# A change to a kernel

A Trainium2 kernel in raw Bass. Each change is traced through the code before it is run; then its result is given, and at the end why.

## The inputs

From the reference program:

~~~python
kernel_name = 'mk_macaron_d1_jaxref_r8_585781'
_drawn_inputs = setup_inputs
def setup_inputs(seed: int=0):
    np.random.seed(seed)
    _w = jnp.asarray
    def _L0_attn_setup():
        import jax, jax.numpy as jnp
        import numpy as np
        B, T, C = (2, 256, 256)
        NH, NKV = (16, 4)
        HD = C // NH
        def _rope(x):
            D = x.shape[-1]
            t = x.shape[-2]
            inv_freq = 1.0 / 10000.0 ** (jnp.arange(0, D, 2, dtype=jnp.float32) / D)
            freqs = jnp.arange(t, dtype=jnp.float32)[:, None] * inv_freq[None, :]
            emb = jnp.concatenate([freqs, freqs], axis=-1)
            cos, sin = (jnp.cos(emb), jnp.sin(emb))
            x1, x2 = (x[..., :D // 2], x[..., D // 2:])
            rotated = jnp.concatenate([-x2, x1], axis=-1)
            return x * cos + rotated * sin
        key = jax.random.key(seed)
        ks = jax.random.split(key, 5)
        w = lambda k, shape: jax.random.normal(k, shape, jnp.float32) * 0.02
        return {'x': jax.random.normal(ks[0], (B, T, C), jnp.float32), 'Wq': w(ks[1], (C, C)), 'Wk': w(ks[2], (C, NKV * HD)), 'Wv': w(ks[3], (C, NKV * HD)), 'Wproj': w(ks[4], (C, C))}
    _L0_attn_in = _L0_attn_setup()
    def _L0_ffn_setup():
        import jax, jax.numpy as jnp
        import numpy as np
        DIM = 256
        HID = 704
        ZERO_POINT = 128.0
        def _qlinear(x, wq, scale):
            W = (wq.astype(jnp.float32) - ZERO_POINT) * scale[:, None]
            return jnp.einsum('bsd,hd->bsh', x, W)
        key = jax.random.key(seed)
        ks = jax.random.split(key, 7)
        B, S = (4, 256)
        sg = jax.random.uniform(ks[1], (HID,)) * (0.02 / np.sqrt(DIM)) + 0.0001
        su = jax.random.uniform(ks[3], (HID,)) * (0.02 / np.sqrt(DIM)) + 0.0001
        sd = jax.random.uniform(ks[5], (DIM,)) * (0.02 / np.sqrt(HID)) + 0.0001
        return {'x': jax.random.normal(ks[0], (B, S, DIM), dtype=jnp.float32), 'wq_gate': jax.random.randint(ks[2], (HID, DIM), 0, 32, dtype=jnp.int32), 's_gate': sg, 'wq_up': jax.random.randint(ks[4], (HID, DIM), 0, 32, dtype=jnp.int32), 's_up': su, 'wq_down': jax.random.randint(ks[6], (DIM, HID), 0, 32, dtype=jnp.int32), 's_down': sd}
    _L0_ffn_in = _L0_ffn_setup()
    _d = {'L0_attn_x': _L0_attn_in['x'], 'L0_attn_Wq': _L0_attn_in['Wq'], 'L0_attn_Wk': _L0_attn_in['Wk'], 'L0_attn_Wv': _L0_attn_in['Wv'], 'L0_attn_Wproj': _L0_attn_in['Wproj'], 'L0_ffn_wq_gate': _L0_ffn_in['wq_gate'], 'L0_ffn_s_gate': _L0_ffn_in['s_gate'], 'L0_ffn_wq_up': _L0_ffn_in['wq_up'], 'L0_ffn_s_up': _L0_ffn_in['s_up'], 'L0_ffn_wq_down': _L0_ffn_in['wq_down'], 'L0_ffn_s_down': _L0_ffn_in['s_down']}
    _x0 = _d['L0_attn_x']
    _d['L0_attn_x'] = jax.random.normal(jax.random.fold_in(jax.random.key(seed), 1), (4, 512, 256), dtype=_x0.dtype)
    del _x0
    return _d
def setup_inputs(seed=0):
    import zlib
    import numpy as np
    out = dict(_drawn_inputs(seed))
    spreads = {}
    factors = {'L0_attn_Wq': 8.0,
     'L0_attn_Wk': 8.0,
     'L0_attn_Wv': 4.586,
     'L0_attn_Wproj': 4.811,
     'L0_ffn_s_gate': 8.0,
     'L0_ffn_s_up': 8.0,
     'L0_ffn_s_down': 8.0}
    for name, (base, spread) in spreads.items():
        noise = np.random.default_rng([zlib.crc32(name.encode()), seed]).standard_normal(out[name].shape)
        drawn = base * np.exp(spread * noise) if base else spread * noise
        out[name] = jnp.asarray(drawn.astype(out[name].dtype))
    for name, factor in factors.items():
        out[name] = (out[name] * factor).astype(out[name].dtype)
    return out
~~~

## The kernel

This version passes the check below. Parts that the changes do not touch are left out, as marked.

~~~python
from contextlib import ExitStack
import concourse.bass as bass
from concourse import mybir
F32 = mybir.dt.float32
F32R = mybir.dt.float32r
BF16 = mybir.dt.bfloat16
I32 = mybir.dt.int32
ACT = mybir.ActivationFunctionType
ALU = mybir.AluOpType
AX = mybir.AxisListType
P = 128
B, T, C = 4, 512, 256
HEADS, KV, HD = 16, 4, 16
HID = 704
NT = T // P
KC = C // P
FULL = HID // P
REST = HID - FULL * P
HT = FULL + 1
QKV = C + 2 * KV * HD
QK = C + KV * HD
ROT = HEADS + KV
ST = 64
UNITS_S = 12
UNITS_P = 10
VW = HD + 1
PASSES = 3
NEG = -3.0e38
EPS = 1e-5
def score_units():
    units = [(0, (0, 2)), (0, (1, 3)), (1, (0, 2)), (1, (1, 3))]
    return units + [(j, (h,)) for j in (2, 3) for h in range(4)]
def prob_units():
    return ([[(h, 0, 0)] for h in range(4)] + [[(h, 1, 0), (h, 3, 384)] for h in range(4)]
            + [[(h, 2, 0), (h + 2, 2, 256)] for h in range(2)])
def prob_place(h, kt, j):
    if kt == 0:
        return h, P * j
    if kt == 1:
        return 4 + h, P * (j - 1)
    if kt == 3:
        return 4 + h, 384
    return 8 + h % 2, 256 * (h // 2) + P * (j - 2)
def build(nc, x, wq, wk, wv, wproj, w_gate, s_gate, w_up, s_up, w_down, s_down, rope, out):
    with ExitStack() as ctx:
        def sb(name, shape, dt=F32):
            return ctx.enter_context(nc.sbuf_tensor(name, shape, dt))
        def sem(name):
            return ctx.enter_context(nc.semaphore(name))
        bank = [ctx.enter_context(nc.psum_tensor(f"bank{i}", [P, 512], F32)) for i in range(8)]
# ... lines 51 to 55 left out
        pv_bank, m_bank = bank[6], bank[7]
        X = sb("X", [P, B * NT, C])
# ... lines 58 to 70 left out
        ident = sb("ident", [P, P])
        ident_b = sb("ident_b", [P, P], BF16)
        causal_b = sb("causal_b", [P, P], BF16)
        pT = sb("pT", [P, 2, UNITS_P, 512])
# ... lines 75 to 96 left out
        hf = sb("hf", [P, 2, T])
# ... lines 98 to 100 left out
        def idle(buffer):
            return buffer[:, :, 0:ROT * HD].rearrange("p s (h d) -> p s h d", d=HD)
        rot_a, rot_b = idle(sg), idle(hf)
        rot = sb("rot", [P, 2, ROT, HD])
        qtok = sb("qtok", [P, NT, HEADS, ST])
        ktok = sb("ktok", [P, NT, KV, 2, ST])
        vtok = sb("vtok", [P, NT, KV, VW])
        qst = sb("qst", [P, HEADS // 2, T], F32R)
        kst = sb("kst", [P, KV, T], F32R)
        mneg = sb("mneg", [P, 2, NT, 4])
        mpart = sb("mpart", [P, 2, NT, 2, 2, 2])
        mT = hl[0:8, KC:KC + 2, :]
        rec = sb("rec", [P, 16])
        ytok = sb("ytok", [P, NT, C])
        yh, yl = hh[:, 0:KC, :], hl[:, 0:KC, :]
        x0_in, x_in, w_in, c_in = sem("x0_in"), sem("x_in"), sem("w_in"), sem("c_in")
        const = sem("const")
        const_b = sem("const_b")
        pads = sem("pads")
        wf_ready = sem("wf_ready")
        wT_ready, wTh_done, wTl_done = sem("wT_ready"), sem("wTh_done"), sem("wTl_done")
        w3h_done, w3l_done = sem("w3h_done"), sem("w3l_done")
        stats_done, mv_done, veps_done, rstd_done = (sem(n) for n in ("stats_done", "mv_done", "veps_done", "rstd_done"))
        xn_done, xT_ready, xh_done, xl_done = (sem(n) for n in ("xn_done", "xT_ready", "xh_done", "xl_done"))
        gate_ready, up_ready, silu_done = sem("gate_ready"), sem("up_ready"), sem("silu_done")
        h_done, hh_done, hl_done, down_done = (sem(n) for n in ("h_done", "hh_done", "hl_done", "down_done"))
        delta_done, x_done = sem("delta_done"), sem("x_done")
        qkv_ready, v_done, rot_ab, rot_done = (sem(n) for n in ("qkv_ready", "v_done", "rot_ab", "rot_done"))
        hi_done, lo_done = sem("hi_done"), sem("lo_done")
        stack_ready, stack_act, stack_dve = sem("stack_ready"), sem("stack_act"), sem("stack_dve")
        s_ready, smax_done = sem("s_ready"), sem("smax_done")
        mh_done, ml_done, mT_ready, mT_done = (sem(n) for n in ("mh_done", "ml_done", "mT_ready", "mT_done"))
        m_rows = [sem("m_rows0"), sem("m_rows1")]
        p_ready, exp_done, sel_done, pv_done = (sem(n) for n in ("p_ready", "exp_done", "sel_done", "pv_done"))
        rec_done, y_done = sem("rec_done"), sem("y_done")
        yT_ready, yh_done, yl_done, proj_ready = (sem(n) for n in ("yT_ready", "yh_done", "yl_done", "proj_ready"))
        stored = sem("stored")
        sum_done = sem("sum_done")
        dve_turn, pool_turn = sem("dve_turn"), sem("pool_turn")
        x_rows = x.rearrange("b (t p) c -> p (b t) c", p=P)
        out_rows = out.rearrange("b (t p) c -> p (b t) c", p=P)
        W_DMAS = 4 + 2 + 4 + 1
        C_DMAS = 5
        PRIMED = 1
        primed = dict(pe=[down_done, mT_ready, pv_done], dve=[h_done, x_done, yl_done, mT_done, y_done, ml_done],
                      act=[hi_done], pool=[hl_done, lo_done, rot_done])
        X_PER_CHUNK = 2
        def tiles(c, first, count):
            return bass.ds(c * NT + first, count)
        def loop(eng, body):
            with eng.Fori(0, B - 1) as c:
                body(c, c + 1)
            body(B - 1, 0)
        block = ctx.enter_context(nc.Block())
        @block.sync
        def _(sp):
            sp.dma_start(X[:, 0:NT, :], x_rows[:, 0:NT, :]).then_inc(x0_in, 16)
            sp.dma_start(wi[:, 0:FULL, :], w_gate[0:FULL * P, :].rearrange("(m p) c -> p m c", p=P)).then_inc(w_in, 16)
# ... lines 159 to 161 left out
            sp.dma_start(wdi[:, :, :], w_down.rearrange("(m p) h -> p m h", p=P)).then_inc(w_in, 16)
            sp.dma_start(sd_raw[:, :], s_down.rearrange("(a c) -> a c", a=1).to_broadcast([P, C])).then_inc(w_in, 16)
            with nc.allow_non_contiguous_dma("scales, one per hidden row"):
                sp.dma_start(s_gu[:, 0:FULL], s_gate[0:FULL * P].rearrange("(m p) -> p m", p=P)).then_inc(w_in, 16)
# ... lines 166 to 176 left out
            def batch(b):
                for g in range(KV):
                    sp.wait_ge(mT_done, PRIMED + KV * b + g + 1)
                    for half in range(2):
                        for pair in range(2):
                            row = ST * half + 3 * HD
                            src = 4 * half + 2 * pair
                            sp.dma_start(qst[row:row + 2, 2 * g + pair, :].bitcast(F32),
                                         mT[src:src + 2, g % 2, :].bitcast(F32)).then_inc(m_rows[g % 2], 16)
# ... lines 186 to 192 left out
        def _(pe):
            def split3(acc, ah, al, bh, bl, start, stop, check=False):
                pe.matmul(acc, ah, bh, start=start, stop=False, skip_group_check=check)
                pe.matmul(acc, ah, bl, start=False, stop=False, skip_group_check=check)
                return pe.matmul(acc, al, bh, start=False, stop=stop, skip_group_check=check)
            def transpose_weights():
                pe.wait_ge(const, 2)
                n = 0
                for k in range(KC):
                    for first in range(0, 2 * FULL + 1, 4):
# ... lines 203 to 206 left out
                        for m in range(width):
                            last = pe.transpose(gu_bank[n % 4][:, P * m:P * m + P],
                                                wf[:, first + m, P * k:P * k + P], ident[:, :])
                        last.then_inc(wT_ready, 1)
                        n += 1
                pe.wait_ge(wf_ready, 2)
# ... lines 213 to 221 left out
            def transpose_x(n):
                pe.wait_ge(xn_done, NT * n + NT)
                pe.wait_ge(xl_done, KC * n)
                for k in range(KC):
                    for t in range(NT):
                        last = pe.transpose(tr_bank[k][:, P * t:P * t + P], xn[:, t, P * k:P * k + P], ident[:, :])
                    last.then_inc(xT_ready, 1)
            def ffn(base, stage):
                def hidden(n, acc, m):
                    for k in range(KC):
                        cols = slice(P * m, P * m + P)
                        last = split3(acc, guh[:, k, cols], gul[:, k, cols], xh[:, k, :], xl[:, k, :],
                                      start=(k == 0), stop=(k == KC - 1))
                    return last
                def gate_up(n, i):
                    pe.wait_ge(h_done, PRIMED + HT * n + max(i - 1, 0))
                    if i < FULL:
                        hidden(n, gu_bank[2 * i % 4][:, :], i).then_inc(gate_ready, 1)
                        hidden(n, gu_bank[(2 * i + 1) % 4][:, :], FULL + 1 + i).then_inc(up_ready, 1)
                    else:
                        hidden(n, gu_bank[2 * i % 4][:, :], FULL).then_inc(gate_ready, 1)
                def down(n, kt):
                    pe.wait_ge(hl_done, PRIMED + HT * n + kt + 1)
                    rows = P if kt < FULL else REST
                    for t in range(NT):
                        cols = slice(P * t, P * t + P)
                        last = split3(down_bank[t // 2][:, C * (t % 2):C * (t % 2) + C],
                                      hh[0:rows, kt, cols], hl[0:rows, kt, cols], dh[0:rows, kt, :], dl[0:rows, kt, :],
                                      start=(kt == 0 and t % 2 == 0), stop=(kt == HT - 1), check=True)
                    last.then_inc(down_done, 1)
                def chunk(c, following):
                    n = c + base
                    pe.wait_ge(xl_done, KC * (c + stage * B) + KC)
                    gate_up(n, 0)
                    gate_up(n, 1)
                    gate_up(n, 2)
                    pe.wait_ge(x_done, PRIMED + X_PER_CHUNK * (c + stage * B))
                    down(n, 0)
                    gate_up(n, 3)
                    down(n, 1)
                    gate_up(n, 4)
                    down(n, 2)
                    gate_up(n, 5)
                    if following is not None:
                        transpose_x(c + stage * B + 1)
                    for kt in range(3, HT):
                        down(n, kt)
# ... lines 269 to 274 left out
            def attention():
                def qkv(b):
                    pe.wait_ge(xl_done, KC * (b + B) + KC)
                    pe.wait_ge(x_done, PRIMED + X_PER_CHUNK * (b + B))
                    pe.wait_ge(yl_done, PRIMED + KC * b)
                    for t in range(NT):
                        cols = slice(P * t, P * t + P)
                        for k in range(KC):
                            last = split3(bank[t][:, 0:QKV], xh[:, k, cols], xl[:, k, cols],
                                          w3h[:, k, :], w3l[:, k, :], start=(k == 0), stop=(k == KC - 1))
                        last.then_inc(qkv_ready, 1)
                def stacks(b):
                    for t in range(NT):
                        pe.wait_ge(lo_done, PRIMED + 2 * NT * b + 2 * t + 2)
                    pe.wait_ge(rot_ab, 3 * NT * (b + 1))
                    for j in range(12):
                        if j >= 4:
                            pe.wait_ge(stack_act if j % 2 == 0 else stack_dve, 6 * b + (j - 4) // 2 + 1)
                        for t in range(NT):
                            if j % 3 == 0:
# ... lines 295 to 298 left out
                            last = pe.transpose(bank[j % 4][:, P * t:P * t + P], src, ident[:, :])
                        last.then_inc(stack_ready, 1)
                def scores(b, g, i):
                    v = UNITS_S * g + i
                    if v == 0:
                        pe.wait_ge(stack_act, 6 * b + 6)
                        pe.wait_ge(stack_dve, 6 * b + 6)
                    if v >= 3:
                        pe.wait_ge(smax_done, KV * UNITS_S * b + v - 2)
                    acc = s_bank[v % 3]
                    j, heads = score_units()[i]
                    keys = P * (j + 1)
                    for a, h in enumerate(heads):
                        rows = slice(ST * (h % 2), ST * (h % 2) + ST)
                        pe.matmul(acc[:, keys * a:keys * a + keys],
                                  qst[rows, 2 * g + h // 2, P * j:P * j + P], kst[rows, g, 0:keys],
                                  start=(a == 0), stop=False, skip_group_check=True)
                    for a in range(len(heads)):
                        last = pe.matmul(acc[:, keys * (a + 1) - P:keys * (a + 1)], ident_b[:, :], causal_b[:, :],
                                         start=False, stop=(a == len(heads) - 1), skip_group_check=True)
                    last.then_inc(s_ready, 1)
                def maxima(b, g):
                    pe.wait_ge(ml_done, PRIMED + KV * b + g + 1)
                    pe.wait_ge(mT_done, PRIMED + KV * b + g)
                    for j in range(NT):
                        last = pe.transpose(m_bank[0:8, P * j:P * j + P],
                                            mpart[:, g % 2, j, :, :, :].rearrange("p a b c -> p (a b c)"), ident[:, :])
                    last.then_inc(mT_ready, 1)
                def shifted(b, g, i):
                    w = UNITS_P * g + i
                    if i == 0:
                        pe.wait_ge(m_rows[g % 2], 16 * PRIMED + 16 * 4 * (2 * b + g // 2 + 1))
                    if w >= 3:
                        pe.wait_ge(exp_done, KV * UNITS_P * b + w - 2)
                    blocks = prob_units()[i]
                    for a, (h, kt, col) in enumerate(blocks):
                        rows = slice(ST * (h % 2), ST * (h % 2) + ST)
                        n = T - P * kt
                        last = pe.matmul(p_bank[w % 3][:, col:col + n],
                                         kst[rows, g, P * kt:P * kt + P], qst[rows, 2 * g + h // 2, P * kt:T],
                                         start=(a == 0), stop=(a == len(blocks) - 1), skip_group_check=True)
                    last.then_inc(p_ready, 1)
                def values(b, g, h):
                    if h == 0:
                        pe.wait_ge(sel_done, 4 * (KV * b + g + 1))
                        pe.wait_ge(y_done, PRIMED + KV * b + g)
                    for j in range(NT):
                        at = VW * (NT * h + j)
                        for kt in range(j + 1):
                            u, col = prob_place(h, kt, j)
                            last = pe.matmul(pv_bank[:, at:at + VW], pT[:, g % 2, u, col:col + P], vtok[:, kt, g, :],
                                             start=(kt == 0), stop=(kt == j))
                    if h == 3:
                        last.then_inc(pv_done, 1)
                def project(b):
                    pe.wait_ge(y_done, PRIMED + KV * b + KV)
                    pe.wait_ge(smax_done, KV * UNITS_S * (b + 1))
                    for k in range(KC):
                        for t in range(NT):
                            last = pe.transpose(bank[k][:, P * t:P * t + P], ytok[:, t, P * k:P * k + P], ident[:, :])
                        last.then_inc(yT_ready, 1)
                    pe.wait_ge(yl_done, PRIMED + KC * b + KC)
                    for t in range(NT):
                        cols = slice(P * t, P * t + P)
                        for k in range(KC):
                            last = split3(bank[2 + t // 2][:, C * (t % 2):C * (t % 2) + C], yh[:, k, cols], yl[:, k, cols],
                                          wph[:, k, :], wpl[:, k, :], start=(k == 0), stop=(k == KC - 1))
                        if t % 2:
                            last.then_inc(proj_ready, 1)
                def batch(b, following):
                    qkv(b)
                    stacks(b)
                    for slot in range(KV + 3):
                        for i in range(UNITS_S):
                            if slot < KV:
                                scores(b, slot, i)
                            if i == 2 and 1 <= slot <= KV:
                                maxima(b, slot - 1)
                            if 0 <= slot - 2 < KV and i < UNITS_P:
                                shifted(b, slot - 2, i)
                            if 0 <= slot - 3 < KV and i % 3 == 2:
                                values(b, slot - 3, i // 3)
                    pe.wait_ge(exp_done, KV * UNITS_P * (b + 1))
                    transpose_x(b + B + 1)
                    project(b)
                pe.wait_ge(h_done, PRIMED + HT * B)
                pe.wait_ge(const_b, 3)
                pe.wait_ge(w3l_done, 2)
                pe.wait_ge(pads, 4)
                loop(pe, batch)
            for s in primed["pe"]:
                pe.sem_inc(s, PRIMED)
            transpose_weights()
            transpose_x(0)
            pe.wait_ge(wTl_done, 9)
            ffn(0, 0)
            attention()
            pe.wait_ge(yl_done, PRIMED + KC * B)
            pe.wait_ge(x_done, PRIMED + 2 * B * X_PER_CHUNK)
            ffn(B, 2)
        @block.vector
        def _(dve):
# ... lines 401 to 414 left out
            def normalize(n, c):
                dve.wait_ge(rstd_done, n + 1)
                dve.wait_ge(xT_ready, KC * n)
                for t in range(NT):
                    dve.tensor_scalar(xn[:, t, :], X[:, tiles(c, t, 1), :].rearrange("p a c -> p (a c)"),
                                      mean[:, t:t + 1], rstd[:, t:t + 1], ALU.subtract, ALU.mult).then_inc(xn_done, 1)
            def low_x(n):
                for k in range(KC):
                    dve.wait_ge(xh_done, KC * n + k + 1)
                    dve.tensor_tensor(xl[:, k, :], tr_bank[k][:, :], xh[:, k, :].bitcast(F32), ALU.subtract).then_inc(xl_done, 1)
            def prepare():
                dve.wait_ge(w_in, 16 * (W_DMAS - 1))
                dve.tensor_scalar(wf[:, :, :], wi[:, :, :], 128.0, None, ALU.subtract).then_inc(wf_ready, 1)
                dve.tensor_scalar(wdf[:, :, :], wdi[:, :, :], 128.0, None, ALU.subtract).then_inc(wf_ready, 1)
                dve.tensor_scalar(sd_half[:, :], sd_raw[:, :], 0.5, None, ALU.mult).then_inc(wf_ready, 1)
                dve.wait_ge(x0_in, 16)
                row_stats(0, 0)
# ... lines 432 to 452 left out
            def ffn(base, stage):
                def hidden(n, i):
                    rows = P if i < FULL else REST
                    dve.wait_ge(silu_done, HT * n + i + 1)
                    if i < FULL:
                        dve.wait_ge(up_ready, FULL * n + i + 1)
                    dve.wait_ge(hl_done, PRIMED + HT * n + max(i - 1, 0))
                    u, s = ((2 * i + 1) % 4, FULL + 1 + i) if i < FULL else (2 * i % 4, FULL)
                    dve.scalar_tensor_tensor(hf[0:rows, i % 2, :], gu_bank[u][0:rows, :], s_gu[0:rows, s:s + 1],
                                             sg[0:rows, i % 2, :], ALU.mult, ALU.mult).then_inc(h_done, 1)
                def add_down(n, c, done):
                    dve.wait_ge(down_done, PRIMED + HT * n + HT)
                    for p in range(2):
                        dve.wait_ge(x_done, PRIMED + done + p)
                        dve.tensor_tensor(delta[:, :, :], down_bank[p][:, :].rearrange("p (a c) -> p a c", a=2),
                                          sd_half[:, :].rearrange("p (a c) -> p a c", a=1).to_broadcast([P, 2, C]),
                                          ALU.mult).then_inc(delta_done, 1)
                        dve.wait_ge(delta_done, 2 * n + p + 1)
                        rows = X[:, tiles(c, 2 * p, 2), :]
                        dve.tensor_tensor(rows, rows, delta[:, :, :], ALU.add).then_inc(x_done, 1)
                def chunk(c, following):
                    n = c + base
                    nx = c + stage * B + 1
                    hidden(n, 0)
                    if following is not None:
                        row_stats(nx, following)
                    hidden(n, 1)
                    hidden(n, 2)
                    if following is not None:
                        normalize(nx, following)
                    for i in range(3, HT):
                        hidden(n, i)
                    if following is not None:
                        low_x(nx)
                    add_down(n, c, X_PER_CHUNK * (c + stage * B))
# ... lines 488 to 493 left out
            def attention():
                def rotary(b, t):
                    s = t % 2
                    qk = bank[t][:, 0:QK].rearrange("p (h d) -> p h d", d=HD)
                    dve.wait_ge(v_done, NT * b + t + 1)
                    dve.wait_ge(rot_done, PRIMED + NT * b + max(t - 1, 0))
                    def table(which, a, z):
                        return cs[:, t, which, a:z].rearrange("p (a d) -> p a d", a=1).to_broadcast([P, ROT, z - a])
                    half = HD // 2
                    dve.tensor_tensor(rot_a[:, s, :, :], qk, table(0, 0, HD), ALU.mult).then_inc(rot_ab, 1)
                    dve.tensor_tensor(rot_b[:, s, :, 0:half], qk[:, :, half:HD], table(1, 0, half), ALU.mult).then_inc(rot_ab, 1)
                    dve.tensor_tensor(rot_b[:, s, :, half:HD], qk[:, :, 0:half], table(1, half, HD), ALU.mult).then_inc(rot_ab, 1)
                def copy_stack(b, j):
                    dve.wait_ge(stack_ready, 12 * b + j + 1)
                    dst = kst[:, j // 3, :] if j % 3 == 0 else qst[:, 2 * (j // 3) + j % 3 - 1, :]
                    dve.tensor_copy(dst, bank[j % 4][:, :]).then_inc(stack_dve, 1)
                def row_max(b, g, i):
                    v = UNITS_S * g + i
                    j, heads = score_units()[i]
                    keys = P * (j + 1)
                    if i == 0:
                        dve.wait_ge(ml_done, PRIMED + KV * b + max(g - 1, 0))
                    dve.wait_ge(s_ready, KV * UNITS_S * b + v + 1)
                    dst = mneg[:, g % 2, j, heads[0]:heads[-1] + 1:2] if len(heads) == 2 else \
                        mneg[:, g % 2, j, heads[0]:heads[0] + 1]
                    dve.tensor_reduce(dst, s_bank[v % 3][:, 0:keys * len(heads)].rearrange("p (a k) -> p a k", k=keys),
                                      AX.X, ALU.max, negate=True).then_inc(smax_done, 1)
                def split_max(b, g):
                    dve.wait_ge(smax_done, KV * UNITS_S * b + UNITS_S * (g + 1))
                    dve.wait_ge(mT_ready, PRIMED + KV * b + max(g - 1, 0))
                    src = mneg[:, g % 2, :, :].rearrange("p j (pair half) -> p j half pair", half=2)
                    for half in range(2):
                        dve.tensor_copy(mpart[:, g % 2, :, half, :, 0].bitcast(F32R), src[:, :, half, :]).then_inc(mh_done, 1)
                    for half in range(2):
                        dve.wait_ge(mh_done, 2 * KV * b + 2 * g + 1 + half)
                        last = dve.tensor_tensor(mpart[:, g % 2, :, half, :, 1], src[:, :, half, :],
                                                 mpart[:, g % 2, :, half, :, 0], ALU.subtract)
                    last.then_inc(ml_done, 1)
                def copy_max(b, g):
                    dve.wait_ge(mT_ready, PRIMED + KV * b + g + 1)
                    dve.wait_ge(m_rows[g % 2], 16 * PRIMED + 16 * 4 * (2 * b + g // 2))
                    dve.tensor_copy(mT[:, g % 2, :], m_bank[0:8, :]).then_inc(mT_done, 1)
                def heads_out(b, g):
                    dve.wait_ge(pv_done, PRIMED + KV * b + g + 1)
                    dve.wait_ge(y_done, PRIMED + KV * b + g)
                    pv = pv_bank[:, 0:VW * 16].rearrange("p (h j d) -> p h j d", h=4, j=NT)
                    dve.reciprocal(rec[:, :], pv_bank[:, HD:VW * 16:VW]).then_inc(rec_done, 1)
                    dve.wait_ge(rec_done, KV * b + g + 1)
                    inv = rec[:, :].rearrange("p (h j a) -> p h j a", h=4, a=1).to_broadcast([P, 4, NT, HD])
                    dst = ytok[:, :, 64 * g:64 * g + 64].rearrange("p j (h d) -> p h j d", h=4)
                    dve.tensor_tensor(dst, pv[:, :, :, 0:HD], inv, ALU.mult).then_inc(y_done, 1)
                def batch(b, following):
                    n = b + B + 1
                    for t in range(NT):
                        rotary(b, t)
                    for j in range(1, 12, 2):
                        copy_stack(b, j)
                    for slot in range(KV + 4):
                        for i in range(UNITS_S):
                            if slot < KV:
                                row_max(b, slot, i)
                            if i == 3 and 0 <= slot - 4 < KV:
                                heads_out(b, slot - 4)
                            if i == 5 and 1 <= slot <= KV:
                                copy_max(b, slot - 1)
                        if slot < KV:
                            split_max(b, slot)
                        if slot == 4:
                            row_stats(n, following)
                        if slot == 5:
                            normalize(n, following)
                    low_x(n)
                    for k in range(KC):
                        dve.wait_ge(yh_done, KC * b + k + 1)
                        dve.tensor_tensor(yl[:, k, :], bank[k][:, :], yh[:, k, :].bitcast(F32), ALU.subtract).then_inc(yl_done, 1)
                    for p in range(2):
                        dve.wait_ge(proj_ready, 2 * b + p + 1)
                        rows = X[:, tiles(b, 2 * p, 2), :]
                        dve.tensor_tensor(rows, bank[2 + p][:, :].rearrange("p (a c) -> p a c", a=2), rows,
                                          ALU.add).then_inc(x_done, 1)
# ... lines 574 to 585 left out
        def _(act):
            def high_x(n):
                for k in range(KC):
                    act.wait_ge(xT_ready, KC * n + k + 1)
                    act.activation(xh[:, k, :], tr_bank[k][:, :], ACT.Copy).then_inc(xh_done, 1)
            def prepare():
                n = 0
                for k in range(KC):
                    for first in range(0, 2 * FULL + 1, 4):
                        a, b = P * first, min(P * (first + 4), 2 * HID)
                        act.wait_ge(wT_ready, n + 1)
                        act.activation(guh[:, k, a:b], gu_bank[n % 4][:, 0:b - a], ACT.Copy).then_inc(wTh_done, 1)
                        n += 1
                for kt in range(0, HT, 2):
                    act.wait_ge(wT_ready, n + 1)
                    if kt + 1 < FULL:
                        act.activation(dh[:, kt:kt + 2, :].rearrange("p a c -> p (a c)"), gu_bank[n % 4][:, :],
                                       ACT.Copy).then_inc(wTh_done, 1)
                    else:
                        act.activation(dh[:, kt, :], gu_bank[n % 4][:, 0:C], ACT.Copy).then_inc(w3h_done, 1)
                        act.activation(dh[0:REST, kt + 1, :], gu_bank[n % 4][0:REST, C:2 * C], ACT.Copy).then_inc(w3h_done, 1)
                        act.wait_ge(w3h_done, 2)
                        act.wait_ge(const, 5)
                        act.activation(ez[:, :], neg_half[:, 0:1], ACT.Copy).then_inc(wTh_done, 1)
                    n += 1
                high_x(0)
                act.wait_ge(c_in, 16 * C_DMAS)
                act.activation(w3h[:, :, :], w3[:, :, :], ACT.Copy).then_inc(w3h_done, 1)
                act.activation(wph[:, :, :], wp[:, :, :], ACT.Copy).then_inc(w3h_done, 1)
            def ffn(base, stage):
                def silu(n, i):
                    rows = slice(0, P) if i < FULL else slice(REST, P)
                    m = i if i < FULL else FULL
                    act.wait_ge(gate_ready, HT * n + i + 1)
                    act.wait_ge(h_done, PRIMED + HT * n + max(i - 1, 0))
                    act.activation(sg[0:P - rows.start, i % 2, :], gu_bank[2 * i % 4][rows, :], ACT.Silu,
                                   scale=s_gu[rows, m:m + 1]).then_inc(silu_done, 1)
                def high_h(n, i):
                    rows = P if i < FULL else REST
                    act.wait_ge(h_done, PRIMED + HT * n + i + 1)
                    if i == 0:
                        act.wait_ge(down_done, PRIMED + HT * n)
                    act.activation(hh[0:rows, i, :], hf[0:rows, i % 2, :], ACT.Copy).then_inc(hh_done, 1)
                def chunk(c, following):
                    n = c + base
                    silu(n, 0)
                    for i in range(1, HT):
                        silu(n, i)
                        high_h(n, i - 1)
                    high_h(n, HT - 1)
                    if following is not None:
                        high_x(c + stage * B + 1)
                if stage == 0:
                    loop(act, chunk)
                else:
                    with act.Fori(0, B - 1) as c:
                        chunk(c, c + 1)
                    chunk(B - 1, None)
            def attention():
                def batch(b, following):
                    for t in range(NT):
                        act.wait_ge(qkv_ready, NT * b + t + 1)
                        act.activation(vtok[:, t, :, 0:HD], bank[t][:, QK:QKV].rearrange("p (g d) -> p g d", d=HD),
                                       ACT.Copy).then_inc(v_done, 1)
                    for t in range(NT):
                        s = t % 2
                        act.wait_ge(rot_done, PRIMED + NT * b + t + 1)
                        q = rot[:, s, 0:HEADS, :].rearrange("p h (a d) -> p h a d", a=1).to_broadcast([P, HEADS, 2, HD])
                        qd = qtok[:, t, :, :].rearrange("p h (a d) -> p h a d", a=4)[:, :, 0::2, :][:, :, 0:2, :]
                        for a in (0, 2):
                            act.activation(qtok[:, t, :, HD * a:HD * a + HD].bitcast(F32R), rot[:, s, 0:HEADS, :],
                                           ACT.Copy).then_inc(hi_done, 1)
                        for half in range(2):
                            for a in range(2):
                                act.activation(ktok[:, t, :, half, HD * a:HD * a + HD].bitcast(F32R), rot[:, s, HEADS:, :],
                                               ACT.Copy).then_inc(hi_done, 1)
                    for j in range(0, 12, 2):
                        act.wait_ge(stack_ready, 12 * b + j + 1)
                        dst = kst[:, j // 3, :] if j % 3 == 0 else qst[:, 2 * (j // 3) + j % 3 - 1, :]
                        act.activation(dst, bank[j % 4][:, :], ACT.Copy).then_inc(stack_act, 1)
                    for g in range(KV):
                        for i in range(UNITS_P):
                            w = UNITS_P * g + i
                            act.wait_ge(p_ready, KV * UNITS_P * b + w + 1)
                            if i == 0:
                                act.wait_ge(pv_done, PRIMED + KV * b + max(g - 1, 0))
                            act.activation(pT[:, g % 2, i, :], p_bank[w % 3][:, :], ACT.Exp,
                                           scale=float(HD) ** -0.5).then_inc(exp_done, 1)
                    high_x(b + B + 1)
                    for k in range(KC):
                        act.wait_ge(yT_ready, KC * b + k + 1)
                        act.activation(yh[:, k, :], bank[k][:, :], ACT.Copy).then_inc(yh_done, 1)
                loop(act, batch)
            ez = sg[:, 0, 0:1]
            for s in primed["act"]:
                act.sem_inc(s, PRIMED)
            prepare()
            ffn(0, 0)
            attention()
            ffn(B, 2)
        @block.gpsimd
        def _(pool):
            def constants():
                pool.memset(ident[:, :], 1.0).then_inc(const, 1)
                pool.wait_ge(const, 1)
                pool.affine_select(out=ident[:, :], in_=ident[:, :], compare_op=ALU.is_equal, fill=0.0, base=0,
                                   pattern=[[1, P]], channel_multiplier=-1).then_inc(const, 1)
                pool.memset(neg_half[:, :], -0.5).then_inc(const, 1)
                pool.memset(inv_c[:, :], 1.0 / C).then_inc(const, 1)
                pool.memset(eps[:, :], EPS).then_inc(const, 1)
                pool.memset(causal_b[:, :], 0.0).then_inc(const_b, 1)
                pool.wait_ge(const, 2)
                pool.tensor_copy(ident_b[:, :], ident[:, :]).then_inc(const_b, 1)
                pool.wait_ge(const_b, 1)
                pool.affine_select(out=causal_b[:, :], in_=causal_b[:, :], compare_op=ALU.is_ge, fill=NEG, base=0,
                                   pattern=[[-1, P]], channel_multiplier=1).then_inc(const_b, 1)
            def padding():
                pool.memset(qtok[:, :, :, 3 * HD:], 0.0).then_inc(pads, 1)
                pool.memset(ktok[:, :, :, :, 3 * HD + 2:], 0.0).then_inc(pads, 1)
                pool.memset(ktok[:, :, :, :, 3 * HD:3 * HD + 2], 1.0).then_inc(pads, 1)
                pool.memset(vtok[:, :, :, HD:VW], 1.0).then_inc(pads, 1)
            def deviation(n):
                pool.wait_ge(mv_done, NT * n + NT)
                pool.wait_ge(xn_done, NT * n)
                pool.wait_ge(sum_done, 2 * n + 2)
                pool.tensor_tensor(mean[:, :], row_sum[:, :], inv_c[:, :], ALU.mult).then_inc(veps_done, 1)
                pool.tensor_tensor(veps[:, :], mv[:, :, 1], eps[:, :], ALU.add).then_inc(veps_done, 1)
                pool.wait_ge(veps_done, 2 * n + 2)
                pool.tensor_tensor(rstd[:, :], veps[:, :], neg_half[:, :], ALU.pow).then_inc(rstd_done, 1)
            def split_projections():
                pool.wait_ge(w3h_done, 3)
                pool.tensor_tensor(w3l[:, :, :], w3[:, :, :], w3h[:, :, :].bitcast(F32), ALU.subtract).then_inc(w3l_done, 1)
                pool.wait_ge(w3h_done, 4)
                pool.tensor_tensor(wpl[:, :, :], wp[:, :, :], wph[:, :, :].bitcast(F32), ALU.subtract).then_inc(w3l_done, 1)
            def ffn(base, stage):
                def low_h(n, i):
                    rows = P if i < FULL else REST
                    pool.wait_ge(hh_done, HT * n + i + 1)
                    pool.tensor_tensor(hl[0:rows, i, :], hf[0:rows, i % 2, :], hh[0:rows, i, :].bitcast(F32),
                                       ALU.subtract).then_inc(hl_done, 1)
                def chunk(c, following):
                    for i in range(HT):
                        low_h(c + base, i)
                        if i == 0 and following is not None:
                            deviation(c + stage * B + 1)
# ... lines 731 to 736 left out
            def attention():
                def wait_exp(count):
                    pool.wait_ge(exp_done, count)
                    pool.sem_inc(pool_turn, 1)
                def mask(g, first, count, col, step):
                    units = pT[:, g % 2, first:UNITS_P, :].rearrange("p u n -> p (u n)")
                    view = units.rearrange("p (a n) -> p a n", n=step)[:, 0:count, col:col + P]
                    pool.affine_select(out=view, in_=view, compare_op=ALU.is_ge, fill=0.0, base=0,
                                       pattern=[[0, count], [1, P]], channel_multiplier=-1).then_inc(sel_done, 1)
                def batch(b, following):
                    for t in range(NT):
                        s = t % 2
                        pool.wait_ge(rot_ab, 3 * (NT * b + t + 1))
                        pool.wait_ge(hi_done, PRIMED + 6 * (NT * b + max(t - 1, 0)))
                        pool.wait_ge(lo_done, PRIMED + 2 * (NT * b + max(t - 1, 0)))
                        pool.tensor_tensor(rot[:, s, :, :], rot_a[:, s, :, :], rot_b[:, s, :, :], ALU.add).then_inc(rot_done, 1)
                        pool.wait_ge(hi_done, PRIMED + 6 * (NT * b + t + 1))
                        pool.tensor_tensor(qtok[:, t, :, HD:2 * HD], rot[:, s, 0:HEADS, :], qtok[:, t, :, 0:HD],
                                           ALU.subtract).then_inc(lo_done, 1)
                        k_src = rot[:, s, HEADS:, :]
                        pool.tensor_tensor(ktok[:, t, :, 0, 2 * HD:3 * HD], k_src, ktok[:, t, :, 0, 0:HD], ALU.subtract)
                        pool.tensor_tensor(ktok[:, t, :, 1, 2 * HD:3 * HD], k_src, ktok[:, t, :, 1, 0:HD],
                                           ALU.subtract).then_inc(lo_done, 1)
                    for g in range(KV):
                        exps = KV * UNITS_P * b + UNITS_P * g
                        wait_exp(exps + 4)
                        mask(g, 0, 4, 0, 512)
                        wait_exp(exps + 8)
                        mask(g, 4, 4, 0, 512)
                        mask(g, 4, 4, 384, 512)
                        wait_exp(exps + 10)
                        mask(g, 8, 4, 0, 256)
                        if g == 2:
                            deviation(b + B + 1)
                loop(pool, batch)
# ... lines 772 to 781 left out
def rope_tables():
    import numpy as np
    inv = (np.float32(1.0) / np.float32(10000.0) ** (np.arange(0, HD, 2, dtype=np.float32) / np.float32(HD))).astype(np.float32)
    angle = (np.arange(T, dtype=np.float32)[:, None] * inv[None, :]).astype(np.float32)
    cos, sin = np.cos(angle), np.sin(angle)
    table = np.stack([np.concatenate([cos, cos], 1), np.concatenate([-sin, sin], 1)], 1)
    return np.ascontiguousarray(table.reshape(NT, P, 2, HD).transpose(1, 0, 2, 3)).astype(np.float32)
_INS = ["L0_attn_x", "L0_attn_Wq", "L0_attn_Wk", "L0_attn_Wv", "L0_attn_Wproj", "L0_ffn_wq_gate", "L0_ffn_s_gate",
        "L0_ffn_wq_up", "L0_ffn_s_up", "L0_ffn_wq_down", "L0_ffn_s_down"]
def kernel(**inputs):
    import numpy as np
    import concourse.bacc as bacc
    from concourse.bass_utils import run_bass_kernel_spmd as run
    nc = bacc.Bacc("TRN2", target_bir_lowering=False, num_devices=1)
    arrays = {f"{n}_dram": np.ascontiguousarray(inputs[n]) for n in _INS}
    arrays["rope_dram"] = rope_tables()
    args = [nc.dram_tensor(n, a.shape, mybir.dt.from_np(a.dtype), kind="ExternalInput").ap() for n, a in arrays.items()]
    out = nc.dram_tensor("out_dram", (B, T, C), F32, kind="ExternalOutput").ap()
    build(nc, *args, out)
    return run(nc, [arrays], core_ids=[0]).results[0]["out_dram"]
~~~

## The check

Each version is built for the chip and then run in the instruction-level simulator with its race detector on. The run must end, and the outputs must be finite and agree with the reference within bounds. A version can fail by a data race, a semaphore race, a deadlock, NaN or inf, wrong values, a read of memory that it has not written, or a refusal by the build. The simulator fills memory that was never written with NaN and refuses most reads of bytes that still belong to an earlier tile. The race detector takes semaphore waits and drains, with what follows from them, as order. Queue order serves between TensorE's matmuls and transposes, except in the row-tile case below; on another engine it does not order a compute instruction's write after an earlier compute instruction's read, whatever the distance. It also counts as data races, when nothing orders them, two engines on one PSUM bank and 32-partition quadrant, reads included; two matmuls from different row tiles of one tiling mode into one bank and quadrant; and two Pool instructions in which different Q7 cores both read or both write the same 16 partitions, the cores being counted from each operand's start partition. A wait on an engine's compute instruction covers its earlier compute instructions. Most reads of SBUF or PSUM bytes last written under another tensor's name are refused, padding included.

## Change 1, to the kernel above

~~~diff
--- before.py
+++ after.py
@@ -23,7 +23,7 @@
 ST = 64
 UNITS_S = 12
 UNITS_P = 10
-VW = HD + 1
+VW = 32
 PASSES = 3
 NEG = -3.0e38
 EPS = 1e-5
@@ -111,6 +111,7 @@
         mpart = sb("mpart", [P, 2, NT, 2, 2, 2])
         mT = hl[0:8, KC:KC + 2, :]
         rec = sb("rec", [P, 16])
+        o_sb = hf[:, 0, :]
         ytok = sb("ytok", [P, NT, C])
         yh, yl = hh[:, 0:KC, :], hl[:, 0:KC, :]
         x0_in, x_in, w_in, c_in = sem("x0_in"), sem("x_in"), sem("w_in"), sem("c_in")
@@ -132,7 +133,7 @@
         mh_done, ml_done, mT_ready, mT_done = (sem(n) for n in ("mh_done", "ml_done", "mT_ready", "mT_done"))
         m_rows = [sem("m_rows0"), sem("m_rows1")]
         p_ready, exp_done, sel_done, pv_done = (sem(n) for n in ("p_ready", "exp_done", "sel_done", "pv_done"))
-        rec_done, y_done = sem("rec_done"), sem("y_done")
+        o_done, oT_ready, rec_done, y_done = (sem(n) for n in ("o_done", "oT_ready", "rec_done", "y_done"))
         yT_ready, yh_done, yl_done, proj_ready = (sem(n) for n in ("yT_ready", "yh_done", "yl_done", "proj_ready"))
         stored = sem("stored")
         sum_done = sem("sum_done")
@@ -143,7 +144,7 @@
         C_DMAS = 5
         PRIMED = 1
         primed = dict(pe=[down_done, mT_ready, pv_done], dve=[h_done, x_done, yl_done, mT_done, y_done, ml_done],
-                      act=[hi_done], pool=[hl_done, lo_done, rot_done])
+                      act=[hi_done, o_done], pool=[hl_done, lo_done, rot_done])
         X_PER_CHUNK = 2
         def tiles(c, first, count):
             return bass.ds(c * NT + first, count)
@@ -320,6 +321,7 @@
                 def maxima(b, g):
                     pe.wait_ge(ml_done, PRIMED + KV * b + g + 1)
                     pe.wait_ge(mT_done, PRIMED + KV * b + g)
+                    pe.wait_ge(y_done, PRIMED + KV * b)
                     for j in range(NT):
                         last = pe.transpose(m_bank[0:8, P * j:P * j + P],
                                             mpart[:, g % 2, j, :, :, :].rearrange("p a b c -> p (a b c)"), ident[:, :])
@@ -338,18 +340,23 @@
                                          kst[rows, g, P * kt:P * kt + P], qst[rows, 2 * g + h // 2, P * kt:T],
                                          start=(a == 0), stop=(a == len(blocks) - 1), skip_group_check=True)
                     last.then_inc(p_ready, 1)
-                def values(b, g, h):
-                    if h == 0:
+                def values(b, g, kt):
+                    if kt == 0:
                         pe.wait_ge(sel_done, 4 * (KV * b + g + 1))
-                        pe.wait_ge(y_done, PRIMED + KV * b + g)
+                        pe.wait_ge(o_done, PRIMED + KV * b + g)
+                    for h in range(4):
+                        u, col = prob_place(h, kt, kt)
+                        last = pe.matmul(pv_bank[VW * h:VW * h + VW, P * kt:T], vtok[:, kt, g, :],
+                                         pT[:, g % 2, u, col:col + T - P * kt], start=(kt == 0), stop=(kt == NT - 1))
+                    if kt == NT - 1:
+                        last.then_inc(pv_done, 1)
+                def outputs(b, g):
+                    pe.wait_ge(o_done, PRIMED + KV * b + g + 1)
+                    pe.wait_ge(mT_done, PRIMED + KV * b + KV)
+                    pe.wait_ge(y_done, PRIMED + KV * b + g)
                     for j in range(NT):
-                        at = VW * (NT * h + j)
-                        for kt in range(j + 1):
-                            u, col = prob_place(h, kt, j)
-                            last = pe.matmul(pv_bank[:, at:at + VW], pT[:, g % 2, u, col:col + P], vtok[:, kt, g, :],
-                                             start=(kt == 0), stop=(kt == j))
-                    if h == 3:
-                        last.then_inc(pv_done, 1)
+                        last = pe.transpose(m_bank[:, P * j:P * j + P], o_sb[:, P * j:P * j + P], ident[:, :])
+                    last.then_inc(oT_ready, 1)
                 def project(b):
                     pe.wait_ge(y_done, PRIMED + KV * b + KV)
                     pe.wait_ge(smax_done, KV * UNITS_S * (b + 1))
@@ -374,17 +381,20 @@
                                 scores(b, slot, i)
                             if i == 2 and 1 <= slot <= KV:
                                 maxima(b, slot - 1)
+                            if i == 6 and 0 <= slot - 4 < KV:
+                                outputs(b, slot - 4)
                             if 0 <= slot - 2 < KV and i < UNITS_P:
                                 shifted(b, slot - 2, i)
                             if 0 <= slot - 3 < KV and i % 3 == 2:
                                 values(b, slot - 3, i // 3)
+                    outputs(b, KV - 1)
                     pe.wait_ge(exp_done, KV * UNITS_P * (b + 1))
                     transpose_x(b + B + 1)
                     project(b)
                 pe.wait_ge(h_done, PRIMED + HT * B)
                 pe.wait_ge(const_b, 3)
                 pe.wait_ge(w3l_done, 2)
-                pe.wait_ge(pads, 4)
+                pe.wait_ge(pads, 5)
                 loop(pe, batch)
             for s in primed["pe"]:
                 pe.sem_inc(s, PRIMED)
@@ -534,14 +544,14 @@
                     dve.wait_ge(m_rows[g % 2], 16 * PRIMED + 16 * 4 * (2 * b + g // 2))
                     dve.tensor_copy(mT[:, g % 2, :], m_bank[0:8, :]).then_inc(mT_done, 1)
                 def heads_out(b, g):
-                    dve.wait_ge(pv_done, PRIMED + KV * b + g + 1)
+                    dve.wait_ge(oT_ready, KV * b + g + 1)
                     dve.wait_ge(y_done, PRIMED + KV * b + g)
-                    pv = pv_bank[:, 0:VW * 16].rearrange("p (h j d) -> p h j d", h=4, j=NT)
-                    dve.reciprocal(rec[:, :], pv_bank[:, HD:VW * 16:VW]).then_inc(rec_done, 1)
+                    o = m_bank[:, :].rearrange("p (j h d) -> p j h d", j=NT, h=4)
+                    dve.reciprocal(rec[:, :], m_bank[:, HD:512:VW]).then_inc(rec_done, 1)
                     dve.wait_ge(rec_done, KV * b + g + 1)
-                    inv = rec[:, :].rearrange("p (h j a) -> p h j a", h=4, a=1).to_broadcast([P, 4, NT, HD])
-                    dst = ytok[:, :, 64 * g:64 * g + 64].rearrange("p j (h d) -> p h j d", h=4)
-                    dve.tensor_tensor(dst, pv[:, :, :, 0:HD], inv, ALU.mult).then_inc(y_done, 1)
+                    inv = rec[:, :].rearrange("p (j h a) -> p j h a", j=NT, a=1).to_broadcast([P, NT, 4, HD])
+                    dst = ytok[:, :, 64 * g:64 * g + 64].rearrange("p j (h d) -> p j h d", h=4)
+                    dve.tensor_tensor(dst, o[:, :, :, 0:HD], inv, ALU.mult).then_inc(y_done, 1)
                 def batch(b, following):
                     n = b + B + 1
                     for t in range(NT):
@@ -552,7 +562,7 @@
                         for i in range(UNITS_S):
                             if slot < KV:
                                 row_max(b, slot, i)
-                            if i == 3 and 0 <= slot - 4 < KV:
+                            if i == 9 and 0 <= slot - 4 < KV:
                                 heads_out(b, slot - 4)
                             if i == 5 and 1 <= slot <= KV:
                                 copy_max(b, slot - 1)
@@ -642,6 +652,10 @@
                         chunk(c, c + 1)
                     chunk(B - 1, None)
             def attention():
+                def copy_outputs(b, g):
+                    act.wait_ge(pv_done, PRIMED + KV * b + g + 1)
+                    act.wait_ge(oT_ready, KV * b + g) if g else act.wait_ge(yl_done, PRIMED + KC * b)
+                    act.activation(o_sb[:, :], pv_bank[:, :], ACT.Copy).then_inc(o_done, 1)
                 def batch(b, following):
                     for t in range(NT):
                         act.wait_ge(qkv_ready, NT * b + t + 1)
@@ -663,14 +677,19 @@
                         act.wait_ge(stack_ready, 12 * b + j + 1)
                         dst = kst[:, j // 3, :] if j % 3 == 0 else qst[:, 2 * (j // 3) + j % 3 - 1, :]
                         act.activation(dst, bank[j % 4][:, :], ACT.Copy).then_inc(stack_act, 1)
-                    for g in range(KV):
+                    for g in range(KV + 1):
                         for i in range(UNITS_P):
+                            if i == 3 and g >= 2:
+                                copy_outputs(b, g - 2)
+                            if g == KV:
+                                continue
                             w = UNITS_P * g + i
                             act.wait_ge(p_ready, KV * UNITS_P * b + w + 1)
                             if i == 0:
                                 act.wait_ge(pv_done, PRIMED + KV * b + max(g - 1, 0))
                             act.activation(pT[:, g % 2, i, :], p_bank[w % 3][:, :], ACT.Exp,
                                            scale=float(HD) ** -0.5).then_inc(exp_done, 1)
+                    copy_outputs(b, KV - 1)
                     high_x(b + B + 1)
                     for k in range(KC):
                         act.wait_ge(yT_ready, KC * b + k + 1)
@@ -703,7 +722,8 @@
                 pool.memset(qtok[:, :, :, 3 * HD:], 0.0).then_inc(pads, 1)
                 pool.memset(ktok[:, :, :, :, 3 * HD + 2:], 0.0).then_inc(pads, 1)
                 pool.memset(ktok[:, :, :, :, 3 * HD:3 * HD + 2], 1.0).then_inc(pads, 1)
-                pool.memset(vtok[:, :, :, HD:VW], 1.0).then_inc(pads, 1)
+                pool.memset(vtok[:, :, :, HD:HD + 1], 1.0).then_inc(pads, 1)
+                pool.memset(vtok[:, :, :, HD + 1:], 0.0).then_inc(pads, 1)
             def deviation(n):
                 pool.wait_ge(mv_done, NT * n + NT)
                 pool.wait_ge(xn_done, NT * n)
~~~

### Trace

1. Hunks in order.
 - `VW = 32`: `vtok` becomes [128, 4, 4, 32], 2048 bytes per partition, from 1088.
 - `o_sb = hf[:, 0, :]`: a view of `hf`, which also carries `rot_b`.
 - Semaphores `o_done` (primed by ACT) and `oT_ready` (not primed).
 - `maxima`: extra wait on `y_done`.
 - `values(b, g, kt)`: transposed product into `pv_bank` (bank 6) quadrants.
 - `outputs`: transposes `o_sb` into `m_bank` (bank 7).
 - `batch` on PE: `outputs` at i == 6 of slots 4 to 6, and once after the loop; `pads` wait 5.
 - `heads_out`: reads `m_bank`; moved from i == 3 to i == 9.
 - ACT: `copy_outputs`, and the loop over g extended to KV + 1.
 - Pool: the `vtok` memset is split into two.

2. `vtok` contents. `HD:HD + 1` gets 1.0 and `HD + 1:` gets 0.0, while ACT writes `0:HD`. All 32 columns have a writer under the name `vtok`, and no two of these writers touch the same bytes. `padding` now counts qtok, ktok, ktok, vtok, vtok = 5 increments, and PE waits for 5. The growth is 960 bytes; the total cannot be formed from the printed lines.

3. Shapes in `values`. The matmul is lhsT `vtok[:, kt, g, :]` [128, 32], rhs `pT[..., col:col + T - P*kt]`, out `pv_bank[32h:32h+32, 128kt:512]`. Does one unit hold all the columns contiguously?
 - kt=0: u=h, col 0, 512 wide.
 - kt=1: u=4+h, col 0, 384 wide, ending where kt=3 starts.
 - kt=2: u=8+h%2, col 256*(h//2), 256 wide.
 - kt=3: u=4+h, col 384, 128 wide.
 These equal the blocks that `prob_units` lays down. Query columns start at 128kt on both sides, so the contraction is right, with the denominator at partition 32h+16.

4. Accumulation bits. The kt=0 matmul of head h has `start` and writes all 512 columns of quadrant h. The Trainium skill's PSUM page limits what a start clears to the bank times the quadrants written, so head 1's start leaves head 0's bits alone. kt=1, 2 and 3 then add on columns whose bits are set. All four heads use full 128-row contraction and differ only in column tile, so the row-tile hazard does not arise. Output starts 0, 32, 64 and 96 are the column-tile positions that the TensorE page admits. `stop` falls on kt=3, covering only columns 384:512, and `skip_group_check` is absent. The page gives `last_mm` no hardware effect; whether the group check objects to a stop narrower than its start is not shown. That remains a risk, not a finding.

5. Layout after the transpose. `o_sb[32h+d, 128j+p]` goes to `m_bank[p, 128j+32h+d]`. `heads_out` views it as "p (j h d)" with d=32; `m_bank[:, HD:512:VW]` gives 16 denominators in (j, h) order, and `rec` is viewed "(j h a)". The destination splits 64 columns as (h d) beneath j, so the orders agree. Each DVE instruction has one PSUM input, and the ACT copy is PSUM to SBUF over 128 partitions, every quadrant written.

6. Does `o_sb` collide with `rot_b` (`hf[:, 0, 0:320]`)? Within batch b, ACT waits `rot_done` ≥ 1+4b+4 before its stacks, so Pool's reads of `rot_b` are over before `copy_outputs(b, 0)`. Pool's earlier `low_h` reads, and ACT's own `high_h` reads through `hh_done`, precede that Pool increment. In the other direction, DVE's `rotary(b+1, 0)` follows `heads_out(b, 3)`, which waited `oT_ready` ≥ 4b+4, so PE has finished reading. The second `ffn` writes `hf` on DVE after the same wait.

7. ACT rewriting `o_sb`. For g=1, 2, 3 it waits `oT_ready` ≥ 4b+g, meaning g transposes are finished. For g=0 it waits `yl_done` ≥ 1+2b: those DVE instructions of batch b−1 come after `heads_out(b−1, 3)` and so after the fourth `oT_ready`. With b=0 there is no earlier transpose of `o_sb`.

8. Bank 6. `values(b, g, 0)` waits `o_done` ≥ 1+4b+g, so the copy of g−1 is done; at b=0, g=0 the prime of 1 meets it. For b=1, g=0 it needs 5, the last copy of batch 0. `copy_outputs` waits `pv_done` ≥ 1+4b+g+1, incremented after kt=3, h=3. DVE's `heads_out` no longer reads this bank.

9. Bank 7. `outputs(b, 0)` waits `mT_done` ≥ 1+4b+4, so all four maxima have been copied out; `outputs(b, g)` waits `y_done` ≥ 1+4b+g, so `heads_out(g−1)` has finished reading. `maxima(b+1, 0)` waits `y_done` ≥ 1+4(b+1), which is the removed danger of overwriting `heads_out(b, 3)`. The definitions of `tr_bank` and `down_bank` are left out. If `down_bank` includes 6 and 7, the `x_done` waits order it in both directions. If `tr_bank` were to include 7, `transpose_x` would race with `heads_out(b, 3)`; its `exp_done` wait suggests banks used by `p_bank`, but the line is unseen.

10. Deadlock, slot 4. PE's order is shifted(2,0), shifted(2,1), then at i=2 `maxima(b, 3)`, shifted(2,2), `values(1, 0)`. `values(1, 0)` needs `o_done` ≥ 4b+2, which comes from `copy_outputs(b, 0)` at ACT g=2, i=3. ACT gets there after exp(2,2), whose `p_ready` PE has already issued, and `pv_done` for g=0 came at slot 3, i=11. No cycle. At i=6 `outputs(b, 0)` needs `mT_done`, from DVE's `copy_max(b, 3)` at i=5, which precedes `heads_out(b, 0)` at i=9. Left at i == 3, `heads_out` would have blocked it; the move to 9 prevents that.

11. Slot 5 and later. ACT at g=3, i=3 needs `pv_done` for g=1 (slot 4, i=11) and `oT_ready` ≥ 4b+1 (slot 4). `outputs(b, 1)` needs `y_done` ≥ 4b+2, from `heads_out(b, 0)`. DVE's `normalize` after slot 5 needs Pool's `deviation`, which follows exp g=2, long issued. In slot 6, `values(3, 0)` needs `o_done` ≥ 4b+4 from `copy_outputs(b, 2)` at g=KV, i=3; that call stands before the `continue`, so it runs. After the loop, `outputs(b, 3)` needs `copy_outputs(b, 3)` and `heads_out(b, 2)` (DVE slot 6, i=9). Then `heads_out(b, 3)` in DVE slot 7 feeds `project`. Per batch, `o_done` gains 4 and `oT_ready` gains 4, matching the next trip's constants.

12. Other buffers. `rec` is rewritten only after `y_done` ≥ 1+4b+g. `vtok` of batch b+1 is written by ACT after it waited for the last `pv_done`. `pT` reuse still has the `pv_done` wait in the exp loop, and `values` still waits all four masks.

13. Weighing. No printed line leaves a race, a cycle or a wrong index. The riskiest new access is ACT's write of `o_sb` over `rot_b` and PE's read of it, closed by `act.wait_ge(rot_done, ...)` on one side and `dve.wait_ge(oT_ready, KV * b + g + 1)` on the other. Residual doubt lies with the group check and the hidden bank table. The forecast is a pass.

Verdict before the run: it passes the check (chance of passing: 82 in 100).

### Result

The version passed the check.

## Why change 1 passed

A near version deadlocked:

~~~text
DeadlockException: Deadlock detected!
simulate(): machine quiescent with 14 timeline(s) still parked — deadlock:
  Core 0: DVE waits for PE, PE waits for DVE.
  The program has branches, so an instruction said to be still to come may never run.
  Core 0: DVE is stuck at I-2866 (EventSemaphore, just before kernel.py:544): mT_ready (Sem143) is 4 and must be >= 5. PE I-791 (Matmult, kernel.py:326) adds 1 on each pass of its loop, and PE is stuck in that loop at I-1124; 7 more instructions would add to it.
[cut]
~~~

From that version to this one:

~~~diff
--- before.py
+++ after.py
@@ -322,5 +322,5 @@
                     pe.wait_ge(ml_done, PRIMED + KV * b + g + 1)
                     pe.wait_ge(mT_done, PRIMED + KV * b + g)
-                    pe.wait_ge(y_done, PRIMED + KV * b + max(g - 2, 0))
+                    pe.wait_ge(y_done, PRIMED + KV * b)
                     for j in range(NT):
                         last = pe.transpose(m_bank[0:8, P * j:P * j + P],
@@ -353,5 +353,6 @@
                 def outputs(b, g):
                     pe.wait_ge(o_done, PRIMED + KV * b + g + 1)
-                    pe.wait_ge(mT_done, PRIMED + KV * b + min(g + 3, KV))
+                    pe.wait_ge(mT_done, PRIMED + KV * b + KV)
+                    pe.wait_ge(y_done, PRIMED + KV * b + g)
                     for j in range(NT):
                         last = pe.transpose(m_bank[:, P * j:P * j + P], o_sb[:, P * j:P * j + P], ident[:, :])
@@ -381,5 +382,5 @@
                             if i == 2 and 1 <= slot <= KV:
                                 maxima(b, slot - 1)
-                            if i == 3 and 0 <= slot - 4 < KV:
+                            if i == 6 and 0 <= slot - 4 < KV:
                                 outputs(b, slot - 4)
                             if 0 <= slot - 2 < KV and i < UNITS_P:
@@ -562,5 +563,5 @@
                             if slot < KV:
                                 row_max(b, slot, i)
-                            if i == 7 and 0 <= slot - 4 < KV:
+                            if i == 9 and 0 <= slot - 4 < KV:
                                 heads_out(b, slot - 4)
                             if i == 5 and 1 <= slot <= KV:
@@ -679,5 +680,5 @@
                     for g in range(KV + 1):
                         for i in range(UNITS_P):
-                            if i == 5 and g >= 2:
+                            if i == 3 and g >= 2:
                                 copy_outputs(b, g - 2)
                             if g == KV:
~~~

The place most easily broken is `m_bank`, shared by `maxima` and the new `outputs`. In slot 4, PE issues `maxima(b, 3)` at i == 2, before `outputs(b, 0)`. DVE issues `copy_max(b, 3)` at i == 5, before `heads_out(b, 0)`.

The near version made `maxima` wait for `PRIMED + KV * b + max(g - 2, 0)`. At b=0, g=3 that is `y_done` 2, which only `heads_out(0, 0)` supplies. That stands behind `copy_max(0, 3)`, which needs `mT_ready` 5: one prime plus three maxima give the 4 in the message. So DVE waits for PE and PE for DVE. The message does not print PE's semaphore, but the printed code closes the cycle: the fifth `mT_ready` comes from `maxima(0, 3)`, which waits for that `y_done`.

The passing line `pe.wait_ge(y_done, PRIMED + KV * b)` asks only for earlier batches' reads. Within a batch, `pe.wait_ge(mT_done, PRIMED + KV * b + KV)` in `outputs` holds every transposed output until all four maxima are copied out. The near version's `min(g + 3, KV)` asked for three at g=0. The rule comes from the code: a wait must not need something queued behind what it blocks. Changing one line without the other: not run.

On a chip. No chip run of this version is shown, and a pass in the simulator leaves that open.

The trace in hindsight. The forecast was right. Steps 9 and 10 decided it: `maxima` waits only for the earlier batch's `heads_out`, `outputs(b, 0)` waits for all four copies, and DVE reaches `copy_max(b, 3)` at i=5 before `heads_out(b, 0)` at i=9. Step 4's doubt over the group check is settled by the version passing the check. Step 9's remarks on `tr_bank` and `down_bank` rested on left-out lines; the pass shows no conflict reported, not where those banks are.

To carry over. When a PSUM bank gains a second producer and consumer in a software-pipelined loop, place each new wait against both queues: an awaited increment must not sit behind an instruction that the waiting engine still has to release.
